# A change to a kernel

A Trainium2 kernel in raw Bass for eight cores. Each change is traced through the code before it is run; then its result is given, and at the end why.

## The inputs

From the reference program:

~~~python
kernel_name = 'mk_seq_preln_d1_jaxref_1024_f6c294'
def setup_inputs(seed: int = 0):
    np.random.seed(seed)
    _w = jnp.asarray
    def _L0_attn_setup():
        import jax, jax.numpy as jnp
        import numpy as np
        B, S, D, G = (2, 2048, 1024, 8)
        key = jax.random.key(seed)
        ks = jax.random.split(key, 7)
        w = 0.02
        return {'hidden_states': jax.random.normal(ks[0], (B, S, D), jnp.float32), 'Wq': jax.random.normal(ks[1], (D, D), jnp.float32) * w, 'bq': jax.random.normal(ks[2], (D,), jnp.float32) * w, 'Wk': jax.random.normal(ks[3], (D, D), jnp.float32) * w, 'bk': jax.random.normal(ks[4], (D,), jnp.float32) * w, 'Wv': jax.random.normal(ks[5], (D, D), jnp.float32) * w, 'bv': jax.random.normal(ks[6], (D,), jnp.float32) * w}
    _L0_attn_in = _L0_attn_setup()
    def _L0_ffn_setup():
        import jax, jax.numpy as jnp
        import numpy as np
        DIM = 1024
        def _reference_tuple_inner(x, W_r, W_k, W_v, mu_r, mu_k):
            B, T, C = x.shape
            x_prev = jnp.concatenate([jnp.zeros((B, 1, C), x.dtype), x[:, :-1, :]], axis=1)
            xr = mu_r * x + (1.0 - mu_r) * x_prev
            xk = mu_k * x + (1.0 - mu_k) * x_prev
            r = jax.nn.sigmoid(jnp.einsum('btc,dc->btd', xr, W_r))
            k = jnp.einsum('btc,dc->btd', xk, W_k)
            k_act = jnp.square(jax.nn.relu(k))
            out = r * jnp.einsum('btc,dc->btd', k_act, W_v)
            new_state = x[:, -1, :]
            return (out, new_state)
        key = jax.random.key(seed)
        ks = jax.random.split(key, 6)
        B, T, C = (8, 2048, DIM)
        x = jax.random.normal(ks[0], (B, T, C), dtype=jnp.float32)
        s = 1.0 / np.sqrt(C)
        W_r = jax.random.uniform(ks[1], (C, C), jnp.float32, -s, s)
        W_k = jax.random.uniform(ks[2], (C, C), jnp.float32, -s, s)
        W_v = jax.random.uniform(ks[3], (C, C), jnp.float32, -s, s)
        mu_r = jax.random.uniform(ks[4], (C,), jnp.float32)
        mu_k = jax.random.uniform(ks[5], (C,), jnp.float32)
        return {'x': x, 'W_r': W_r, 'W_k': W_k, 'W_v': W_v, 'mu_r': mu_r, 'mu_k': mu_k}
    _L0_ffn_in = _L0_ffn_setup()
    _d = {
        "L0_attn_hidden_states": _L0_attn_in["hidden_states"],
        "L0_attn_Wq": _L0_attn_in["Wq"],
        "L0_attn_bq": _L0_attn_in["bq"],
        "L0_attn_Wk": _L0_attn_in["Wk"],
        "L0_attn_bk": _L0_attn_in["bk"],
        "L0_attn_Wv": _L0_attn_in["Wv"],
        "L0_attn_bv": _L0_attn_in["bv"],
        "L0_ffn_W_r": _L0_ffn_in["W_r"],
        "L0_ffn_W_k": _L0_ffn_in["W_k"],
        "L0_ffn_W_v": _L0_ffn_in["W_v"],
        "L0_ffn_mu_r": _L0_ffn_in["mu_r"],
        "L0_ffn_mu_k": _L0_ffn_in["mu_k"],
    }
    _x0 = _d["L0_attn_hidden_states"]
    _d["L0_attn_hidden_states"] = jax.random.normal(jax.random.fold_in(jax.random.key(seed), 1), (4, 4096, 1024), dtype=_x0.dtype)
    del _x0
    return _d
~~~

## The kernel

This version passes the check below. Parts that the changes do not touch are left out, as marked.

~~~python
import numpy as np
import ml_dtypes
import concourse.bass as bass
import concourse.mybir as mybir
from concourse.bass_utils import run_bass_kernel_spmd
F32 = mybir.dt.float32
BF16 = mybir.dt.bfloat16
I32 = mybir.dt.int32
AF = mybir.ActivationFunctionType
OP = mybir.AluOpType
AX = mybir.AxisListType
D = 1024
T = 4096
NH = 8
EPS = 1e-5
W = 228
NSL = 9
NQ = W * NSL
GW = NH * W
NBLK = 4
KPB = 8
SEGS = NBLK * NSL
NIT = SEGS * KPB
NB = NIT // 4
F0 = (NBLK - 1) * NSL
NCH = 5
CW = 2 * W
XW = CW + 1
LAG = 10
RING = 6
SCORE_LIMIT = 60.0 * 32.0
BASE = 16512
CONST_BYTES = 4096
KV0 = BASE + CONST_BYTES
WK0 = KV0 + 65536
WV0 = WK0 + 16384
XNT0 = WV0 + 16384
# ... lines 38 to 47 left out
EG0 = CXO0 + 7296
MT0 = EG0 + 43776
assert MT0 + 912 <= 229376
def unit_plan():
    after = {}
    early = [("V", c, p) for c in (0, 1) for p in range(4)]
    early += [("Q", c, p) for c in (2, 3) for p in range(4)]
    early += [("K", c, p) for c in (2, 3) for p in range(4)]
    early += [("V", c, p) for c in (2, 3) for p in range(4)]
    for n, u in enumerate(early):
        after[2 * n + 1] = u
    for blk in (1, 2):
        c0 = 2 * blk + 2
        late = [(kind, c, p) for kind in "KV" for c in (c0, c0 + 1) for p in range(4)]
# ... lines 62 to 70 stand in the diff
    x_h = nc.dram_tensor("x", [T, D], F32, kind="ExternalInput")
    wq_h = nc.dram_tensor("wq", [256, 4096], F32, kind="ExternalInput")
    wk_h = nc.dram_tensor("wk", [256, 4096], F32, kind="ExternalInput")
    wv_h = nc.dram_tensor("wv", [256, 4096], F32, kind="ExternalInput")
    wf_h = [nc.dram_tensor(n, [D, D], F32, kind="ExternalInput") for n in ("wkT", "wrT", "wvT")]
    cvec_h = nc.dram_tensor("cvec", [128, 40], F32, kind="ExternalInput")
    bv_h = nc.dram_tensor("bvrow", [1, D], F32, kind="ExternalInput")
    ident_h = nc.dram_tensor("ident", [128, 128], BF16, kind="ExternalInput")
# ... lines 79 to 85 stand in the diff
        return nc.alloc_sbuf_tensor_at(name, [128, cols], dt, offset=off)
    c0 = [BASE]
    def const(name, cols, dt):
        size = cols * (2 if dt == BF16 else 4)
        t = at(name, cols, dt, c0[0])
        c0[0] += (size + 31) // 32 * 32
        assert c0[0] <= KV0
# ... lines 93 to 97 left out
    cvec = const("cvecsb", 40, F32)
# ... lines 99 to 114 left out
    kT = [at("kT%d" % i, NH * 1024, BF16, KV0 + 32768 * i) for i in range(2)]
    vN = [at("vN%d" % i, KPB * D, BF16, KV0 + 32768 * i + 16384) for i in range(2)]
    wk = at("wk", 8 * D, BF16, WK0)
    wv = at("wv", 8 * D, BF16, WV0)
    wq = at("wq", 8 * D, BF16, KV0 + 49152)
# ... lines 120 to 126 stand in the diff
    den = [at("den%d" % i, 4 * W, F32, DEN0 + 3648 * i) for i in range(2)]
    d1 = at("d1", 16 * W, BF16, D10)
    cxo = at("cxo", GW, F32, CXO0)
    eg = [at("eg%d" % i, 2 * GW, BF16, EG0 + 7296 * i) for i in range(RING)]
    mtree = at("mtree", W, F32, MT0)
    xs = [at("xs%d" % i, D, F32, A0 + 4096 * i) for i in range(8)]
    gram = [at("gram%d" % i, D, BF16, A0 + 16384 + 2048 * i) for i in range(2)]
# ... lines 134 to 144 stand in the diff
    diff = at("diff", 8 * CW, BF16, KV0 + 16 * CW)
    xk = at("xk", 8 * CW, BF16, KV0 + 32 * CW)
    xnm = at("xnm", 8 * XW, BF16, KV0 + 48 * CW)
    assert 64 * CW <= A0 - XNT0 and 48 * CW + 16 * XW <= 32768
    wvT = at("wvTs", 8 * D, BF16, KV0 + 32768)
    xr = at("xr", 8 * CW, BF16, QSL0)
    rsg = at("rsg", 8 * CW, BF16, DEN0)
    kact = at("kact", 8 * CW, BF16, D10)
    go = [at("go%d" % i, 2 * CW, F32, EG0 + 8 * CW * i) for i in range(4)]
    ps = nc.alloc_psum_tensor("ps", [128, 4096], F32)
    def bank(i, n=512):
        return ps[:, i * 512:i * 512 + n]
    def bank16(i):
        return ps[:, i * 512:(i + 1) * 512].bitcast(BF16)
    def ap(t, off, dims):
        return bass.AP(t, off, [[t.shape[1], 128]] + dims)
    def psap(off, dims):
        return bass.AP(ps, off, [[4096, 128]] + dims)
    def sem(name):
        return nc.alloc_semaphore("k_" + name)
    d_cst, d_bv, d_mini = sem("d_cst"), sem("d_bv"), sem("d_mini")
    d_xs = [sem("d_xs%d" % i) for i in range(8)]
# ... lines 167 to 180 stand in the diff
    s_lv, s_ra = sem("lnvar"), sem("rstda")
    s_bz, s_fr, s_pw, s_flag = sem("bvz"), sem("fr"), sem("pow"), sem("flag")
    s_fill, s_dr, s_half = sem("filled"), sem("drained"), sem("halffilled")
    s_qh, s_qc = sem("queryhalf"), sem("querycopy")
    s_cx, s_gd = sem("ctx"), sem("guard")
    s_d1, s_d2, s_dn, s_ln, s_rc = sem("d1"), sem("d2"), sem("den"), sem("ln"), sem("recip")
    s_pr, s_ea, s_ed = sem("prob"), sem("evact"), sem("evdve")
    s_xq, s_tr, s_st, s_sc, s_m2, s_va = (sem("xsquare"), sem("tree"), sem("sums"), sem("sumcopy"), sem("meansq"),
                                          sem("variance"))
    s_l2, s_r2, s_xc, s_c0, s_mu, s_h0 = (sem("lnvar2"), sem("rstd2"), sem("centred"), sem("column0"), sem("normed"),
                                          sem("halo"))
    s_df, s_mk, s_mr = sem("diff"), sem("mixk"), sem("mixr")
    s_ku, s_ru, s_vu = sem("kunit"), sem("runit"), sem("vunit")
    s_rl, s_sq, s_sg, s_tm, s_fin = sem("relu"), sem("square"), sem("sigm"), sem("gated"), sem("fin")
    start = [("T", t) for t in range(4)] + [("K", 0, 0), ("K", 0, 1)] + [("T", t) for t in range(4, 9)]
# ... lines 196 to 198 left out
    after = unit_plan()
    stream = list(start)
    for n in range(NIT):
        stream += [("S", n, 0), ("S", n, 1)] + ([after[n]] if n in after else [])
        if n == N_SUMS:
            stream.append(("ST",))
    use = {key: u for u, key in enumerate(stream)}
    pair_no = {key: k for k, key in enumerate(key for key in stream if key[0] in "KQV" and len(key) == 3)}
    last_of_chunk = {}
    for key in stream:
        if key[0] in "KQV" and len(key) == 3:
            last_of_chunk[key[1]] = use[key]
    norm_at, stats_at, root_at = {}, {}, {}
    for c, pair in PREP.items():
        for half, p in enumerate(pair):
            if p is None:
                continue
# ... lines 216 to 222 stand in the diff
        units += [("K", c, d) for d in range(8)] + [("R", c, d) for d in range(2)]
        units += [("A", c + 1, h) for h in range(2)] if c + 1 < NCH else []
        units += [("R", c, d) for d in range(2, 8)] + [("V", c, d) for d in range(8)]
    unit_bank = {key: (u % 4 if u < 10 else (u - 8) % 8) for u, key in enumerate(units)}
# ... lines 227 to 230 left out
    def bank_free(e, key):
        prior = bank_prior[key]
        if prior is None:
            if unit_bank[key] < 4:
                e.wait_ge(s_dr, len(stream))
            else:
                e.wait_ge(s_ea, SEGS)
                e.wait_ge(s_ed, SEGS)
# ... lines 239 to 242 left out
        elif prior[0] == "V":
            e.wait_ge(s_tm, 8 * prior[1] + prior[2] + 1)
# ... lines 245 to 248 left out
    def pe_program(e):
        def begin(key):
            u = use[key]
            if u >= 2:
                e.wait_ge(s_dr, u - 1)
            return 2 * (u % 2)
        def turn(t):
# ... lines 256 to 263 left out
            r.then_inc(s_fill, 1)
# ... lines 265 to 268 left out
        def inputs_ready(c):
            if c < 2:
                e.wait_ge(s_dr, use["T", 4 * c + 3] + 1)
# ... lines 272 to 292 left out
        def pair(kind, c, p):
# ... lines 294 to 296 left out
            unit(kind, c, 2 * p + 1, b + 1).then_inc(s_fill, 1)
        def mini_queries():
            b = begin(("QM",))
            e.wait_ge(s_dr, use["T", 8] + 1)
# ... lines 301 to 306 left out
            r.then_inc(s_fill, 1)
        def grams(a):
# ... lines 309 to 311 left out
            for i in range(8):
                o = b * 512 + i * 128
                for cj in range(8):
                    part = w[:, cj * D + i * 128:cj * D + i * 128 + 128]
                    r = e.matmul(ps[:, o:o + 128], part, part, start=(i % 4 == 0 and cj == 0),
                                 stop=(i % 4 == 3 and cj == 7), skip_group_check=True)
            r.then_inc(s_fill, 1)
        def gram_squares(a):
            b = begin(("GG", a))
            e.wait_ge(s_dr, use["G", a] + 1)
            for i in range(8):
                o = b * 512 + i * 128
                part = gram[a][:, i * 128:i * 128 + 128]
                r = e.matmul(ps[:, o:o + 128], part, part, start=(i % 4 == 0), stop=(i % 4 == 3),
                             skip_group_check=True)
            r.then_inc(s_fill, 1)
        def sum_squares():
            b = begin(("O",))
            e.wait_ge(s_fr, 4)
            e.matmul(bank(b, 32), ones[:], fr[:], start=True, stop=True).then_inc(s_fill, 1)
# ... lines 332 to 344 left out
        def scores(n, hf):
# ... lines 346 to 348 left out
            if hf == 0 and kk == 0:
                if s < 2:
                    e.wait_ge(s_qc, 8)
                else:
                    e.wait_ge(d_ql[s % 2], 16 * (s // 2))
                if s % NSL == 0:
                    e.wait_ge(s_dr, use["K", 2 * blk + 1, 3] + 1)
# ... lines 356 to 359 left out
            r.then_inc(s_fill, 1)
        def ctx(m, hf):
            s, kk = m // KPB, m % KPB
            blk = s // NSL
            src = eg[(m // 2) % RING]
            e.wait_ge(s_pr, m // 2 + 1)
            if s % NSL == 0 and hf == 0:
                e.wait_ge(s_dr, use["V", 2 * blk + kk // 4, kk % 4] + 1)
# ... lines 368 to 377 left out
            r.then_inc(s_cx, 1)
        def first_sums():
# ... lines 380 to 383 left out
            r.then_inc(s_fill, 1)
        for n in range(NIT):
# ... lines 386 to 403 left out
            if n in after:
                pair(*after[n])
            if n == N_SUMS:
                first_sums()
        def sums(c, h):
            bank_free(e, ("A", c, h))
            e.wait_ge(s_tr, 6 * c + (6 if h == 0 else 3))
            e.matmul(fbank(("A", c, h), width[c]), ones[:], srhs[:, h * CW:h * CW + width[c]],
                     start=True, stop=True).then_inc(s_st, 1)
        def product(key, w, xin):
            for cj in range(8):
                r = e.matmul(fbank(key, width[key[1]]), w[:, cj * D + key[2] * 128:cj * D + key[2] * 128 + 128],
                             xin[:, cj * CW:cj * CW + width[key[1]]], start=(cj == 0), stop=(cj == 7))
# ... lines 417 to 429 stand in the diff
        def v_u(c, d):
            if c == 0 and d == 0:
                e.wait_ge(d_fl[2], 16)
            e.wait_ge(s_sq, 8 * c + 8)
            bank_free(e, ("V", c, d))
            product(("V", c, d), wvT, kact).then_inc(s_vu, 1)
        for m in range(NIT - LAG, NIT):
            ctx(m, 0)
            ctx(m, 1)
            if m == NIT - 7:
# ... lines 440 to 443 left out
            if m == NIT - 5:
# ... lines 445 to 450 left out
        for c in range(1, NCH):
            for d in range(8):
                k_u(c, d)
            for d in range(8):
                r_u(c, d)
                if d == 1 and c + 1 < NCH:
# ... lines 457 to 460 left out
    def act_program(e):
        def cast(k):
            w = (wk, wq, wv)[k // 2]
            e.wait_ge(d_w[k], 16)
            e.activation(ap(w, 4 * D + (k % 2) * 512, [[D, 4], [1, 512]]),
                         ap(stage[k], 4 * 512, [[512, 4], [1, 512]]), AF.Copy).then_inc(s_wa, 1)
        def drain_of(key):
            u = use[key]
            e.wait_ge(s_fill, u + 1)
            return 2 * (u % 2)
# ... lines 471 to 478 stand in the diff
                h, o = (c // 2) % 2, ((c % 2) * 4 + i // 2) * D + (i % 2) * 512
# ... lines 480 to 489 stand in the diff
            r = unit_evict(kind, c, 2 * p, b)
            if kind == "Q":
                r.then_inc(s_qh, 1)
            drain_of((kind, c, p))
            unit_evict(kind, c, 2 * p + 1, b + 1).then_inc(s_dr, 1)
        cast_after = {("T", 3): 0, ("T", 8): 1, ("K", 0, 3): 2, ("K", 1, 3): 3, ("Q", 0, 1): 4, ("Q", 0, 3): 5}
# ... lines 496 to 499 left out
        for key in start:
            if key[0] == "T":
                b, t = drain_of(key), key[1]
                if t == 8:
                    e.activation(xq4[:], bank16(b)[:, 0:128], AF.Copy).then_inc(s_dr, 1)
                else:
                    e.activation(ap(xnT[t // 4], (t % 4) * 128, [[512, 8], [1, 128]]), bank16(b)[:, 0:1024],
                                 AF.Copy).then_inc(s_dr, 1)
            elif key[0] == "G":
                b = drain_of(key)
                e.activation(gram[key[1]][:], ps[:, b * 512:b * 512 + 1024], AF.Copy).then_inc(s_dr, 1)
            elif key[0] == "GG":
                b = drain_of(key)
                e.activation(gsq[key[1]][:], ps[:, b * 512:b * 512 + 1024], AF.Square).then_inc(s_dr, 1)
            elif key[0] == "O":
                b = drain_of(key)
                e.activation(frs[:], bank(b, 32), AF.Copy).then_inc(s_dr, 1)
            elif key[0] == "QM":
                b = drain_of(key)
                for i in range(8):
                    r = e.activation(qsm[:, i * 4:i * 4 + 4], ps[:, b * 512 + i * 4:b * 512 + i * 4 + 4],
                                     AF.Identity, bias=cvec[:, i:i + 1])
                r.then_inc(s_dr, 1)
            else:
                pair_evict(*key)
# ... lines 525 to 535 stand in the diff
            for h in range(2):
                e.wait_ge(s_st, 2 * (c - 1) + h + 1)
                e.activation(stc[:, h * CW:h * CW + width[c]], fbank(("A", c, h), width[c]), AF.Copy,
                             scale=1.0 / D).then_inc(s_sc, 1)
        def root_var(c):
            var, root = stc[:, CW:CW + width[c]], srhs[:, CW:CW + width[c]]
            e.wait_ge(s_va, c + 1)
            e.activation(var, var, AF.Ln, bias=epsb[:, 0:1]).then_inc(s_l2, 1)
            e.wait_ge(s_l2, c + 1)
            e.activation(root, var, AF.Exp, scale=-0.5).then_inc(s_r2, 1)
        def relu(c, d):
# ... lines 547 to 551 left out
            e.activation(kact[:, d * CW:d * CW + width[c]], fbank(("K", c, d), width[c]), AF.Relu).then_inc(s_rl, 1)
        def square(c, d):
            part = kact[:, d * CW:d * CW + width[c]]
            e.wait_ge(s_rl, 8 * c + d + 1)
            e.activation(part, part, AF.Square).then_inc(s_sq, 1)
        def sigm(c, d):
            e.wait_ge(s_ru, 8 * c + d + 1)
            if c:
                e.wait_ge(s_tm, 8 * c)
            else:
                e.wait_ge(s_rc, NB)
            e.activation(rsg[:, d * CW:d * CW + width[c]], fbank(("R", c, d), width[c]),
                         AF.Sigmoid).then_inc(s_sg, 1)
        def attention(safe):
            def exps(n, hf):
                u = use["S", n, hf]
                o = (n % 2) * GW + hf * 4 * W
                e.wait_ge(s_fill, u + 1)
                if safe:
                    e.wait_ge(s_gd, 2 * n + 2)
# ... lines 572 to 579 stand in the diff
                e.activation(eg[(n // 2) % RING][:, o:o + 4 * W], psap((u % 2) * 1024, [[512, 2], [1, 2 * W]]),
                             AF.Exp, scale=1.0 / 32.0).then_inc(s_dr, 1)
            def log_den(b):
                e.wait_ge(s_dn, b + 1)
# ... lines 584 to 589 left out
            def evacuate(s):
                e.wait_ge(s_cx, 2 * (KPB * s + KPB - 1) + 1)
                if 0 < s <= NSL:
                    e.wait_ge(d_cx, 16 * s)
                elif s:
                    e.wait_ge(d_ca, 16 * (s - NSL))
                e.activation(cxo[:, 0:4 * W], psap(2048, [[512, 2], [1, 2 * W]]), AF.Copy).then_inc(s_ea, 1)
            def roots(t):
                k = (t - 10) // 2
                e.wait_ge(s_mv, t + 3)
                e.activation(veps[:, 0:2], ap(mv, 2 * (t % 4) + 1, [[2, 2]]), AF.Ln,
                             bias=epsb[:, 0:1]).then_inc(s_lv, 1)
                e.wait_ge(s_lv, k + 1)
                e.activation(rstd[:, t % 4:t % 4 + 2], veps[:, 0:2], AF.Exp, scale=-0.5).then_inc(s_ra, 1)
            for n in range(NIT):
# ... lines 605 to 623 left out
                if n == N_SUMS:
                    drain = drain_of(("ST",))
                    e.activation(ap(stc, 0, [[CW, 2], [1, W]]), psap(drain * 512, [[512, 2], [1, W]]), AF.Copy,
                                 scale=1.0 / D).then_inc(s_dr, 1)
# ... lines 628 to 664 left out
    def dve_program(e):
        def stats(src, n, rows=128):
            sl = n % 4
            a, b = bn12[0:rows, sl * 12:sl * 12 + 6], bn12[0:rows, sl * 12 + 6:sl * 12 + 12]
            e.bn_stats(a, src[0:rows, 0:512]).then_inc(s_bn, 1)
            e.bn_stats(b, src[0:rows, 512:1024]).then_inc(s_bn, 1)
            e.wait_ge(s_bn, 2 * n + 2)
        def aggr(n, sl, rows=128):
            s4 = n % 4
            e.bn_aggr(mv[0:rows, sl * 2:sl * 2 + 2], bn12[0:rows, s4 * 12:s4 * 12 + 12]).then_inc(s_mv, 1)
        def norm(dst, src, sl, rows=128):
            e.tensor_scalar(dst[0:rows, :], src[0:rows, :], mv[0:rows, sl * 2:sl * 2 + 1],
                            rstd[0:rows, sl:sl + 1], op0=OP.subtract, op1=OP.mult).then_inc(s_xn, 1)
# ... lines 678 to 688 left out
        def first_norm(t):
            e.wait_ge(s_rs, t + 1)
            if t >= 2:
                e.wait_ge(s_dr, use["T", t - 2] + 1)
# ... lines 693 to 715 left out
        e.wait_ge(s_dr, use["T", 6] + 1)
# ... lines 717 to 720 left out
        e.tensor_tensor(fr[:, 16:24], cvec[:, 8:16], cvec[:, 8:16], op=OP.mult).then_inc(s_fr, 1)
        e.tensor_tensor(fr[:, 24:32], cvec[:, 0:8], cvec[:, 0:8], op=OP.mult).then_inc(s_fr, 1)
# ... lines 723 to 726 left out
        e.tensor_tensor(xt[1][:], xt[1][:], bvhi[:], op=OP.subtract).then_inc(s_bz, 1)
        e.tensor_scalar(bvz[:], bvhi[:], identf[:, 0:1], None, op0=OP.mult).then_inc(s_bz, 1)
        e.wait_ge(s_bz, 3)
        e.scalar_tensor_tensor(bvz[:], xt[1][:], identf[:, 1:2], bvz[:], op0=OP.mult, op1=OP.add).then_inc(s_bz, 1)
        def copy_query(i):
            if i % 2 == 0:
# ... lines 733 to 739 stand in the diff
        for i in range(4, 8):
            copy_query(i)
        cast(5)
        for k in range(2):
# ... lines 744 to 746 left out
        for k in range(2):
            e.wait_ge(s_rs, 10 + k)
            e.wait_ge(s_dr, use["T", 8 - k] + 1)
            norm(xn[k], xt[k], k)
        for a in range(2):
            e.wait_ge(s_dr, use["GG", a] + 1)
            e.tensor_reduce(fr[:, 8 * a:8 * a + 8], ap(gsq[a], 0, [[128, 8], [1, 128]]), axis=AX.X,
                            op=OP.add).then_inc(s_fr, 1)
        e.wait_ge(s_pw, 1)
        e.scalar_tensor_tensor(bnd[:, 0:16], frp[:, 0:16], 32.0, frp[:, 16:32],
                               op0=OP.mult, op1=OP.add).then_inc(s_fr, 1)
        e.wait_ge(s_fr, 5)
        e.tensor_tensor(bnd[:, 16:24], bnd[:, 0:8], bnd[:, 8:16], op=OP.mult).then_inc(s_fr, 1)
        e.wait_ge(s_fr, 6)
        e.tensor_reduce(bnd[:, 24:25], bnd[:, 16:24], axis=AX.X, op=OP.max).then_inc(s_fr, 1)
        e.wait_ge(s_fr, 7)
        e.tensor_scalar(flag[:, 0:1], bnd[:, 24:25], SCORE_LIMIT, None, op0=OP.is_gt).then_inc(s_flag, 1)
        def level(dst, a, b):
            e.tensor_tensor(dst, a, b, op=OP.add).then_inc(s_tr, 1)
        def square_tree(c):
            w = width[c]
            e.wait_ge(s_xq, c + 1)
            level(ap(xsq, 0, [[CW, 4], [1, w]]), ap(xsq, 0, [[CW, 4], [1, w]]), ap(xsq, 4 * CW, [[CW, 4], [1, w]]))
            e.wait_ge(s_tr, 6 * c + 1)
            level(ap(xsq, 0, [[CW, 2], [1, w]]), ap(xsq, 0, [[CW, 2], [1, w]]), ap(xsq, 2 * CW, [[CW, 2], [1, w]]))
            e.wait_ge(s_tr, 6 * c + 2)
            if c:
                e.wait_ge(s_mu, c)
# ... lines 775 to 783 stand in the diff
            level(srhs[:, 0:w], xsq[:, 0:w], xsq[:, CW:CW + w])
        def variance(c):
            w = width[c]
            if c:
                e.wait_ge(s_sc, 2 * c)
            else:
                e.wait_ge(s_dr, use["ST",] + 1)
            e.tensor_tensor(srhs[:, 0:w], stc[:, 0:w], stc[:, 0:w], op=OP.mult).then_inc(s_m2, 1)
            e.wait_ge(s_m2, c + 1)
            e.tensor_tensor(stc[:, CW:CW + w], stc[:, CW:CW + w], srhs[:, 0:w], op=OP.subtract).then_inc(s_va, 1)
# ... lines 794 to 800 stand in the diff
            if c == 0:
                e.memset(col0, 0.0).then_inc(s_c0, 1)
            else:
                e.wait_ge(s_mr, c)
                e.tensor_copy(col0, ap(xnm, width[c - 1], [[XW, 8]])).then_inc(s_c0, 1)
            e.wait_ge(s_c0, c + 1)
            e.wait_ge(s_r2, c + 1)
            e.wait_ge(s_xc, c + 1)
            e.tensor_tensor(ap(xnm, 1, [[XW, 8], [1, w]]), ap(xsq, 0, [[CW, 8], [1, w]]),
                            ap(srhs, CW, [[0, 8], [1, w]]), op=OP.mult).then_inc(s_mu, 1)
        def differ(c):
            w = width[c]
            e.wait_ge(s_mu, c + 1)
            if c == 0:
                row0 = ap(xnm, 1, [[XW, 8]])
                e.tensor_scalar(row0, row0, cvec[:, 32:33], None, op0=OP.mult).then_inc(s_h0, 1)
                e.wait_ge(s_h0, 1)
            e.tensor_tensor(ap(diff, 0, [[CW, 8], [1, w]]), ap(xnm, 1, [[XW, 8], [1, w]]),
                            ap(xnm, 0, [[XW, 8], [1, w]]), op=OP.subtract).then_inc(s_df, 1)
# ... lines 820 to 829 left out
        def mix_r(c):
            w = width[c]
# ... lines 832 to 834 left out
            else:
                e.wait_ge(s_fill, use["S", NIT - 1, 1] + 1)
            for g in range(8):
                r = e.scalar_tensor_tensor(xr[:, g * CW:g * CW + w], diff[:, g * CW:g * CW + w], cvec[:, 16 + g:17 + g],
                                           xnm[:, g * XW:g * XW + w], op0=OP.mult, op1=OP.add)
            r.then_inc(s_mr, 1)
        def gate(c, d):
# ... lines 842 to 856 stand in the diff
                e.wait_ge(s_fill, use["S", n, 1] + 1)
                if n:
                    e.wait_ge(s_gd, 2 * n)
                e.tensor_reduce(mtree[:], psap(0, [[1, W], [512, 4], [W, 2]]), axis=AX.XY,
                                op=OP.max).then_inc(s_gd, 1)
                e.wait_ge(s_gd, 2 * n + 1)
                e.tensor_tensor(both, both, ap(mtree, 0, [[0, 4], [0, 2], [1, W]]),
                                op=OP.subtract).then_inc(s_gd, 1)
            def sum1(b, h):
                q = 2 * b + h
                src = eg[q % RING]
                e.wait_ge(s_dr, use["S", 2 * q + 1, 1] + 1)
                if b:
                    e.wait_ge(s_dn, b)
                e.tensor_tensor(d1[:, h * 8 * W:(h + 1) * 8 * W], ap(src, 0, [[GW, 2], [1, 4 * W]]),
                                ap(src, 4 * W, [[GW, 2], [1, 4 * W]]), op=OP.add).then_inc(s_d1, 1)
            def sum23(b):
                e.wait_ge(s_d1, 2 * b + 2)
                e.tensor_tensor(ap(d1, 0, [[4 * W, 4], [1, 2 * W]]), ap(d1, 0, [[4 * W, 4], [1, 2 * W]]),
                                ap(d1, 2 * W, [[4 * W, 4], [1, 2 * W]]), op=OP.add).then_inc(s_d2, 1)
# ... lines 877 to 879 left out
                e.tensor_tensor(den[b % 2][:], ap(d1, 0, [[4 * W, 4], [1, W]]),
                                ap(d1, W, [[4 * W, 4], [1, W]]), op=OP.add).then_inc(s_dn, 1)
            def scale(b, h):
                q = 2 * b + h
                dst = ap(eg[q % RING], 0, [[GW, 2], [W, 8], [1, W]])
                e.wait_ge(s_rc, b + 1)
                e.tensor_tensor(dst, dst, ap(rr[b % 2], h * 2 * W, [[W, 2], [0, 8], [1, W]]),
                                op=OP.mult).then_inc(s_pr, 1)
            def evacuate(s):
                e.wait_ge(s_cx, 2 * (KPB * s + KPB - 1) + 2)
                if 0 < s <= NSL:
                    e.wait_ge(d_cx, 16 * s)
                elif s:
                    e.wait_ge(d_ca, 16 * (s - NSL))
                e.tensor_copy(cxo[:, 4 * W:8 * W], psap(3072, [[512, 2], [1, 2 * W]])).then_inc(s_ed, 1)
# ... lines 895 to 946 left out
        def channel_mix():
# ... lines 948 to 950 left out
            e.wait_ge(s_cx, 2 * NIT)
            e.wait_ge(d_ca, 16 * (SEGS - 1 - NSL))
            e.tensor_copy(cxo[:, 4 * W:8 * W], psap(3072, [[512, 2], [1, 2 * W]])).then_inc(s_ed, 1)
            normed(1)
            differ(1)
            for c in range(NCH):
                if c:
                    mix_r(c)
                    if c + 1 < NCH:
                        square_tree(c + 1)
                        sum_tree(c + 1)
                        variance(c + 1)
                        centre(c + 1)
                        normed(c + 1)
# ... lines 965 to 972 stand in the diff
        over = e.alloc_register("over_vector")
        e.reg_load(over, flag[0:1, 0:1])
        with e.If_eq(over, 0):
# ... lines 976 to 980 left out
    def pool_program(e):
        def rstd_of(k, n, sl, rows=128):
            e.wait_ge(s_mv, n + 1)
            e.tensor_scalar(veps[0:rows, sl:sl + 1], mv[0:rows, sl * 2 + 1:sl * 2 + 2], EPS, None,
                            op0=OP.add).then_inc(s_ve, 1)
            e.wait_ge(s_ve, k + 1)
            e.tensor_tensor(rstd[0:rows, sl:sl + 1], veps[0:rows, sl:sl + 1], mhalf[0:rows, 0:1],
                            op=OP.pow).then_inc(s_rs, 1)
# ... lines 989 to 992 left out
        for k in range(2):
            rstd_of(9 + k, 9 + k, k)
        e.wait_ge(s_dr, use["O",] + 1)
# ... lines 996 to 1002 stand in the diff
            e.wait_ge(s_ea, s + 1)
            e.wait_ge(s_ed, s + 1)
            if s == NSL:
# ... lines 1006 to 1038 stand in the diff
            if k >= 4:
                e.wait_ge(s_wd, k - 3)
                e.wait_ge(s_wa, k - 3)
            e.dma_start(stage[k][:], w.ap()[(k % 2) * 128:(k % 2) * 128 + 128, :]).then_inc(d_w[k], 16)
# ... lines 1043 to 1046 left out
        def turn_x(t):
            c = t // 4
            e.wait_ge(s_xn, t + 2)
            if t % 4 == 0:
# ... lines 1051 to 1102 stand in the diff
            e.dma_start(xs[t][:], x_rows[t * 128:(t + 1) * 128, :]).then_inc(d_xs[t], 16)
        load_half(0)
        for t in range(4, 8):
            e.dma_start(xs[t][:], x_rows[t * 128:(t + 1) * 128, :]).then_inc(d_xs[t], 16)
# ... lines 1107 to 1110 left out
        e.dma_start(xt[1][:], bass.AP(bv_h, 0, [[0, 128], [1, D]])).then_inc(d_bv, 16)
        load_half(4)
        load_half(5)
        e.wait_ge(s_xn, 9)
        load_x(8)
# ... lines 1116 to 1124 stand in the diff
        turn_x(9)
        for n in range(NIT):
            for t in norm_at.get(n, []):
                turn_x(t)
                turn_x(t + 1)
                if t + 2 < 32:
# ... lines 1131 to 1157 stand in the diff
        def _(e):
            sp_program(e)
        @block.gpsimd
        def _(e):
# ... lines 1162 to 1172 left out
def _in_maps(inputs):
# ... lines 1174 to 1178 left out
    cvec = np.zeros((128, 40), dtype=f32)
# ... lines 1180 to 1214 left out
~~~

## The check

Each version is built for the chip and then run in the instruction-level simulator with its race detector on. The run must end, and the outputs must be finite and agree with the reference within bounds. A version can fail by a data race, a semaphore race, a deadlock, NaN or inf, wrong values, a read of memory that it has not written, or a refusal by the build. The simulator fills memory that was never written with NaN and refuses most reads of bytes that still belong to an earlier tile.

## Change 1, to the kernel above

~~~diff
--- before.py
+++ after.py
@@ -62,9 +62,11 @@
         for n, u in enumerate(late):
             after[72 * blk + 4 * n + 1] = u
     return after
-N_LOAD, N_SQUARE, N_TREE, N_SUMS, N_VAR, N_ROOT = 238, 242, (243, 245), 250, 251, 254
+N_LOAD, N_SQUARE, N_TREE, N_SUMS, N_VAR, N_ROOT = 230, 242, (243, 245), 250, 251, 254
+N_STORE = 246
 N_CENTRE, N_NORM, N_DIFF, N_MIXK, N_LOAD1 = 255, 259, 263, (267, 271), 266
-N_SQUARE1, N_TREE1 = 277, (281, 285)
+N_SQUARE1, N_TREE1 = 280, (282, 286)
+N_WK, N_WR = (180, 184, 188, 192), (208, 212, 216, 220)
 PREP = {2: (None, 8), 3: (14, 19), 4: (56, 60), 5: (66, 78), 6: (123, 129), 7: (139, 147)}
 def build_nc():
     nc = bass.Bass("TRN2", target_bir_lowering=False)
@@ -79,7 +81,8 @@
     identf_h = nc.dram_tensor("identf", [128, 128], F32, kind="ExternalInput")
     xres_h = nc.dram_tensor("xres", [128, NSL * GW], F32, kind="ExternalInput")
     out_h = nc.dram_tensor("out", [128, NSL * GW], F32, kind="ExternalOutput")
-    qd = nc.dram_tensor("qd", [128, NH * NQ], BF16)
+    qd = nc.dram_tensor("qd", [128, NSL * GW], BF16)
+    ctxd = nc.dram_tensor("ctxd", [128, NSL * GW], F32)
     wfd = [nc.dram_tensor("wfd%d" % i, [D, D], BF16) for i in range(3)]
     x_rows = x_h.ap()
     def at(name, cols, dt, off):
@@ -120,7 +123,7 @@
     xnT = [at("xnT%d" % i, 8 * 512, BF16, XNT0 + 8192 * i) for i in range(2)]
     xn = [at("xn%d" % i, D, BF16, XN0 + 2048 * i) for i in range(2)]
     xt = [at("xt%d" % i, D, F32, XT0 + 4096 * i) for i in range(2)]
-    qst = [at("qst%d" % i, 512, BF16, KV0 + 32768 + 1024 * i) for i in range(16)]
+    qst = at("qst", 16 * 512, BF16, KV0 + 32768)
     bvz = at("bvz", D, BF16, BVZ0)
     qsl = at("qsl", 2 * GW, BF16, QSL0)
     rr = [at("rr%d" % i, 4 * W, BF16, RR0 + 1824 * i) for i in range(2)]
@@ -134,11 +137,11 @@
     gsq = [at("gsq%d" % i, D, F32, A0 + 24576 + 4096 * i) for i in range(2)]
     stage = [at("stage%d" % i, 8 * 512, F32, o) for i, o in enumerate(
         (EG0, EG0 + 16384, KV0 + 32768, KV0 + 16384, EG0, EG0 + 16384))]
-    qse = [at("qse%d" % i, 512, BF16, EG0 + 32768 + 1024 * i) for i in range(8)]
+    qse = at("qse", 8 * 512, BF16, EG0 + 32768)
     bvhi = at("bvhi", D, BF16, EG0 + 40960)
     wkT = at("wkTs", 8 * D, BF16, WK0)
     wrT = at("wrTs", 8 * D, BF16, WV0)
-    x1 = at("x1", 8 * CW, F32, XNT0)
+    x1 = [at("x1_%d" % c, 8 * CW, F32, o) for c, o in enumerate((XNT0, XNT0, EG0 + 32 * CW, EG0 + 64 * CW, XNT0))]
     xsq = at("xsq", 8 * CW, F32, XNT0 + 32 * CW)
     srhs = at("srhs", 2 * CW, F32, KV0)
     stc = at("stc", 2 * CW, F32, KV0 + 8 * CW)
@@ -167,14 +170,17 @@
     d_w = [sem("d_w%d" % i) for i in range(6)]
     d_x = [sem("d_x%d" % i) for i in range(2)]
     d_tr = [sem("d_tr%d" % i) for i in range(2)]
-    d_qe = [sem("d_qe%d" % i) for i in range(8)]
+    d_qe = [sem("d_qe%d" % i) for i in range(4)]
     d_qt = [sem("d_qt%d" % i) for i in range(2)]
     d_qm = sem("d_qm")
     d_ql = [sem("d_ql%d" % i) for i in range(2)]
-    d_cx, d_ca, d_in, d_x1 = sem("d_cx"), sem("d_ca"), sem("d_in"), sem("d_xload")
+    d_cx, d_ca, d_o1 = sem("d_cx"), sem("d_ca"), sem("d_o1")
+    d_xr = [sem("d_xr%d" % i) for i in range(2)]
+    d_x1 = [sem("d_xload%d" % i) for i in range(2)]
     d_wf = [sem("d_wf%d" % i) for i in range(3)]
     d_fl = [sem("d_fl%d" % i) for i in range(3)]
     d_oa = [sem("d_oa%d" % i) for i in range(4)]
+    d_o0 = [sem("d_o0_%d" % i) for i in range(4)]
     d_of = sem("d_of")
     s_one, s_bn, s_mv, s_ve, s_rs = sem("ones"), sem("bn"), sem("mv"), sem("veps"), sem("rstd")
     s_xn, s_wd, s_wa = sem("xn"), sem("wcastd"), sem("wcasta")
@@ -216,7 +222,7 @@
             stats_at[p], root_at[p + 1], norm_at[p + 2] = [4 * c + 2 * half], [4 * c + 2 * half], [4 * c + 2 * half]
     slices = [[0]] + [[2 * c - 1, 2 * c] for c in range(1, NCH)]
     width = [W * len(sl) for sl in slices]
-    loaded = [16 * sum(len(sl) for sl in slices[:c + 1]) for c in range(NCH)]
+    loaded = [16 * sum(len(sl) for sl in slices[c % 2:c + 1:2]) for c in range(NCH)]
     units = [("A", 1, 0), ("A", 1, 1)] + [("K", 0, d) for d in range(8)]
     units += [("R", 0, d) for d in range(8)] + [("V", 0, d) for d in range(8)]
     for c in range(1, NCH):
@@ -417,13 +423,13 @@
             return r
         def k_u(c, d):
             if c == 0 and d == 0:
-                e.wait_ge(d_fl[0], 16)
+                e.wait_ge(d_fl[0], 64)
             e.wait_ge(s_mk, c + 1)
             bank_free(e, ("K", c, d))
             product(("K", c, d), wkT, xk).then_inc(s_ku, 1)
         def r_u(c, d):
             if c == 0 and d == 0:
-                e.wait_ge(d_fl[1], 16)
+                e.wait_ge(d_fl[1], 64)
             e.wait_ge(s_mr, c + 1)
             bank_free(e, ("R", c, d))
             product(("R", c, d), wrT, xr).then_inc(s_ru, 1)
@@ -471,8 +477,8 @@
         def unit_evict(kind, c, i, b):
             if kind == "K":
                 if c == 2 and i == 0:
-                    e.wait_ge(d_qt[0], 128)
-                    e.wait_ge(d_qt[1], 128)
+                    e.wait_ge(d_qt[0], 192)
+                    e.wait_ge(d_qt[1], 192)
                 h, o = (c // 2) % 2, i * 1024 + (c % 2) * 512
                 return e.activation(kT[h][:, o:o + 512], bank(b), AF.Identity, bias=cvec[:, 8 + i:9 + i])
             if kind == "V":
@@ -480,10 +486,11 @@
                 return e.activation(vN[h][:, o:o + 512], bank(b), AF.Copy)
             if c < 2:
                 if c == 1:
-                    e.wait_ge(d_qe[i], 16)
+                    e.wait_ge(d_qe[i // 2], 48)
                     e.wait_ge(s_qc, i + 1)
-                return e.activation(qse[i][:], bank(b), AF.Identity, bias=cvec[:, i:i + 1])
-            return e.activation(qst[8 * (c - 2) + i][:], bank(b), AF.Identity, bias=cvec[:, i:i + 1])
+                return e.activation(qse[:, i * 512:(i + 1) * 512], bank(b), AF.Identity, bias=cvec[:, i:i + 1])
+            o = (8 * (c - 2) + i) * 512
+            return e.activation(qst[:, o:o + 512], bank(b), AF.Identity, bias=cvec[:, i:i + 1])
         def pair_evict(kind, c, p):
             b = 2 * (use[kind, c, p] % 2)
             e.wait_ge(s_half, pair_no[kind, c, p] + 1)
@@ -525,11 +532,11 @@
             if key in cast_after:
                 cast(cast_after[key])
         def square_x1(c):
-            e.wait_ge(d_x1, loaded[c])
+            e.wait_ge(d_x1[c % 2], loaded[c])
             if c:
                 e.wait_ge(s_mu, c)
             view = [[CW, 8], [1, width[c]]]
-            e.activation(ap(xsq, 0, view), ap(x1, 0, view), AF.Square).then_inc(s_xq, 1)
+            e.activation(ap(xsq, 0, view), ap(x1[c], 0, view), AF.Square).then_inc(s_xq, 1)
         def copy_sums(c):
             e.wait_ge(s_xc, c)
             e.wait_ge(s_mu, c)
@@ -572,8 +579,8 @@
                 if n == 0:
                     e.wait_ge(s_wd, 6)
                 elif n == 8:
-                    for i in range(8):
-                        e.wait_ge(d_qe[i], 32)
+                    for p in range(4):
+                        e.wait_ge(d_qe[p], 96)
                     e.wait_ge(s_bz, 4)
                 if n >= 2 * RING:
                     e.wait_ge(s_cx, 2 * (n - 2 * RING) + 2)
@@ -733,7 +740,7 @@
                 e.wait_ge(s_qh, i // 2 + 1)
             else:
                 e.wait_ge(s_dr, use["Q", 0, i // 2] + 1)
-            e.tensor_copy(ap(qsl, i * W, [[GW, 2], [1, W]]), ap(qse[i], 0, [[W, 2], [1, W]])).then_inc(s_qc, 1)
+            e.tensor_copy(ap(qsl, i * W, [[GW, 2], [1, W]]), ap(qse, i * 512, [[W, 2], [1, W]])).then_inc(s_qc, 1)
         for i in range(4):
             copy_query(i)
         cast(4)
@@ -775,9 +782,9 @@
             level(srhs[:, CW:CW + w], xsq[:, 0:w], xsq[:, CW:CW + w])
         def sum_tree(c):
             w = width[c]
-            e.wait_ge(d_x1, loaded[c])
+            e.wait_ge(d_x1[c % 2], loaded[c])
             e.wait_ge(s_tr, 6 * c + 3)
-            level(ap(xsq, 0, [[CW, 4], [1, w]]), ap(x1, 0, [[CW, 4], [1, w]]), ap(x1, 4 * CW, [[CW, 4], [1, w]]))
+            level(ap(xsq, 0, [[CW, 4], [1, w]]), ap(x1[c], 0, [[CW, 4], [1, w]]), ap(x1[c], 4 * CW, [[CW, 4], [1, w]]))
             e.wait_ge(s_tr, 6 * c + 4)
             level(ap(xsq, 0, [[CW, 2], [1, w]]), ap(xsq, 0, [[CW, 2], [1, w]]), ap(xsq, 2 * CW, [[CW, 2], [1, w]]))
             e.wait_ge(s_tr, 6 * c + 5)
@@ -794,7 +801,7 @@
         def centre(c):
             view = [[CW, 8], [1, width[c]]]
             e.wait_ge(s_tr, 6 * c + 6)
-            e.tensor_tensor(ap(xsq, 0, view), ap(x1, 0, view), ap(stc, 0, [[0, 8], [1, width[c]]]),
+            e.tensor_tensor(ap(xsq, 0, view), ap(x1[c], 0, view), ap(stc, 0, [[0, 8], [1, width[c]]]),
                             op=OP.subtract).then_inc(s_xc, 1)
         def normed(c):
             w, col0 = width[c], ap(xnm, 0, [[XW, 8]])
@@ -842,15 +849,17 @@
             n = len(slices[c])
             e.wait_ge(s_vu, 8 * c + d + 1)
             e.wait_ge(s_sg, 8 * c + d + 1)
-            if c:
-                e.wait_ge(d_oa[d // 2], 16 * c)
+            if c == 1:
+                e.wait_ge(d_o0[d // 2], 16)
+            elif c:
+                e.wait_ge(d_oa[d // 2], 16 * (c - 1))
             e.tensor_tensor(ap(go[d // 2], (d % 2) * W, [[2 * W, n], [1, W]]),
                             psap(unit_bank["V", c, d] * 512, [[W, n], [1, W]]),
                             ap(rsg, d * CW, [[W, n], [1, W]]), op=OP.mult).then_inc(s_tm, 1)
-        def add_last(d):
-            c, part = NCH - 1, ap(go[d // 2], (d % 2) * W, [[2 * W, 2], [1, W]])
+        def add_x1(c, d):
+            part = ap(go[d // 2], (d % 2) * W, [[2 * W, 2], [1, W]])
             e.wait_ge(s_tm, 8 * c + d + 1)
-            e.tensor_tensor(part, part, ap(x1, d * CW, [[W, 2], [1, W]]), op=OP.add).then_inc(s_fin, 1)
+            e.tensor_tensor(part, part, ap(x1[c], d * CW, [[W, 2], [1, W]]), op=OP.add).then_inc(s_fin, 1)
         def attention(safe):
             def guard(n):
                 both = psap(0, [[512, 4], [W, 2], [1, W]])
@@ -965,8 +974,8 @@
                         differ(c + 1)
                 for d in range(8):
                     gate(c, d)
-                    if c == NCH - 1:
-                        add_last(d)
+                    if c:
+                        add_x1(c, d)
                     if c + 1 < NCH and d < 4:
                         mix_k(c + 1, (2 * d, 2 * d + 1))
         e.wait_ge(s_flag, 1)
@@ -996,7 +1005,7 @@
         e.tensor_tensor(frp[:], frs[:], expo[:], op=OP.pow).then_inc(s_pw, 1)
         e.wait_ge(s_dr, use["QM",] + 1)
         with nc.allow_non_contiguous_dma(reason="eight bytes a head, once"):
-            e.dma_start(bass.AP(qd, 2048, [[NH * NQ, 128], [NQ, 8], [1, 4]]),
+            e.dma_start(bass.AP(qd, (NSL - 1) * GW + W - 4, [[NSL * GW, 128], [W, 8], [1, 4]]),
                         ap(qsm, 0, [[4, 8], [1, 4]])).then_inc(d_qm, 16)
         def add_ctx(s):
             sl = s % NSL
@@ -1006,33 +1015,35 @@
                 e.wait_ge(d_cx, 16 * NSL)
             else:
                 e.wait_ge(d_ca, 16 * (s - NSL))
-            if s >= F0:
-                e.wait_ge(d_in, 16 * (s - F0 + 1))
-            e.dma_start(out_h.ap()[:, sl * GW:(sl + 1) * GW], cxo[:], accum_op=OP.add).then_inc(d_ca, 16)
-        def add_rows(f):
-            if f:
-                e.wait_ge(d_in, 16 * f)
-            e.dma_start(out_h.ap()[:, f * GW:(f + 1) * GW], xres_h.ap()[:, f * GW:(f + 1) * GW],
-                        accum_op=OP.add).then_inc(d_in, 16)
-        def add_out(c, k):
-            sl = slices[c]
-            e.wait_ge(s_tm, 8 * c + 2 * k + 2)
-            e.dma_start(bass.AP(out_h, sl[0] * GW + 2 * k * W, [[NSL * GW, 128], [GW, len(sl)], [1, 2 * W]]),
-                        ap(go[k], 0, [[2 * W, len(sl)], [1, 2 * W]]), accum_op=OP.add).then_inc(d_oa[k], 16)
+            e.dma_start(ctxd.ap()[:, sl * GW:(sl + 1) * GW], cxo[:], accum_op=OP.add).then_inc(d_ca, 16)
+        def add_rest(c):
+            e.wait_ge(d_xr[c % 2], loaded[c])
+            e.wait_ge(d_ca, 16 * (F0 - NSL + slices[c][-1] + 1))
+            for k, sl in enumerate(slices[c]):
+                e.dma_start(ap(x1[c], k * W, [[CW, 8], [1, W]]), bass.AP(ctxd, sl * GW, [[NSL * GW, 128], [W, 8], [1, W]]),
+                            accum_op=OP.add).then_inc(d_x1[c % 2], 16)
+        def add_out(k):
+            e.wait_ge(s_tm, 2 * k + 2)
+            e.wait_ge(d_o1, 16)
+            e.dma_start(out_h.ap()[:, 2 * k * W:2 * k * W + 2 * W], go[k][:, 0:2 * W],
+                        accum_op=OP.add).then_inc(d_o0[k], 16)
         for s in range(NSL, SEGS):
             add_ctx(s)
             if s < NSL + 12:
                 wi, r4 = (s - NSL) // 4, (s - NSL) % 4
                 e.dma_start(wfd[wi].ap()[r4 * 256:(r4 + 1) * 256, :],
                             wf_h[wi].ap()[r4 * 256:(r4 + 1) * 256, :]).then_inc(d_wf[wi], 16)
-            if 2 * NSL < s <= 3 * NSL:
-                add_rows(s - 2 * NSL - 1)
-        for c in range(NCH - 1):
-            for k in range(4):
-                add_out(c, k)
-        e.wait_ge(d_ca, 16 * (SEGS - NSL))
+            if s == F0 + 1:
+                add_rest(0)
+            if s == F0 + 5:
+                add_rest(1)
+        add_rest(2)
         for k in range(4):
-            e.wait_ge(d_oa[k], 16 * (NCH - 1))
+            add_out(k)
+        add_rest(3)
+        add_rest(4)
+        for k in range(4):
+            e.wait_ge(d_o0[k], 16)
     def sp_program(e):
         def load_half(k):
             w = (wk_h, wq_h, wv_h)[k // 2]
@@ -1051,52 +1062,65 @@
                 e.wait_ge(s_fill, last_of_chunk[c - 2] + 1)
             e.dma_start_transpose(ap(xnT[c % 2], (t % 4) * 128, [[512, 8], [1, 128]]),
                                   xn[t % 2][:]).then_inc(d_tr[c % 2], 16)
-        def store_q(c, i):
-            if i % 2 == 0:
-                e.wait_ge(s_qh, 4 * c + i // 2 + 1)
-            else:
-                e.wait_ge(s_dr, use["Q", c, i // 2] + 1)
-            src = qse[i] if c < 2 else qst[8 * (c - 2) + i]
-            e.dma_start(bass.AP(qd, i * NQ + c * 512, [[NH * NQ, 128], [1, 512]]),
-                        src[:]).then_inc(d_qe[i] if c < 2 else d_qt[c - 2], 16)
+        def store_q(c, p):
+            e.wait_ge(s_dr, use["Q", c, p] + 1)
+            src, o = (qse, 2 * p * 512) if c < 2 else (qst, (8 * (c - 2) + 2 * p) * 512)
+            for sl in range(512 * c // W, (512 * c + 511) // W + 1):
+                lo, hi = max(sl * W, 512 * c), min(sl * W + W, 512 * c + 512)
+                e.dma_start(bass.AP(qd, sl * GW + 2 * p * W + lo - sl * W, [[NSL * GW, 128], [W, 2], [1, hi - lo]]),
+                            ap(src, o + lo - 512 * c, [[512, 2], [1, hi - lo]])
+                            ).then_inc(d_qe[p] if c < 2 else d_qt[c - 2], 16)
         def load_q(s):
             sl = s % NSL
             if s < NSL:
                 c = min(3, (sl * W + W - 1) // 512)
                 if c < 2:
-                    for i in range(8):
-                        e.wait_ge(d_qe[i], 16 * (c + 1))
+                    for p in range(4):
+                        e.wait_ge(d_qe[p], 48 * (c + 1))
                 else:
                     for k in range(c - 1):
-                        e.wait_ge(d_qt[k], 128)
+                        e.wait_ge(d_qt[k], 192)
                 if s == NSL - 1:
                     e.wait_ge(d_qm, 16)
             if s >= 2:
                 e.wait_ge(s_fill, use["S", KPB * (s - 2) + KPB - 1, 1] + 1)
-            e.dma_start(qsl[:, (s % 2) * GW:(s % 2) * GW + GW], bass.AP(qd, sl * W, [[NH * NQ, 128], [NQ, 8], [1, W]])
-                        ).then_inc(d_ql[s % 2], 16)
+            e.dma_start(qsl[:, (s % 2) * GW:(s % 2) * GW + GW], qd.ap()[:, sl * GW:(sl + 1) * GW]).then_inc(d_ql[s % 2], 16)
         def store_ctx(s):
             e.wait_ge(s_ea, s + 1)
             e.wait_ge(s_ed, s + 1)
-            e.dma_start(out_h.ap()[:, s * GW:(s + 1) * GW], cxo[:]).then_inc(d_cx, 16)
-        def load_x1(c):
+            e.dma_start(ctxd.ap()[:, s * GW:(s + 1) * GW], cxo[:]).then_inc(d_cx, 16)
+        def load_rest(c):
             if c == 0:
                 e.wait_ge(s_fill, last_of_chunk[7] + 1)
                 e.wait_ge(s_xn, 33)
-            else:
-                e.wait_ge(s_xc, c)
-            e.wait_ge(d_ca, 16 * (F0 - NSL + slices[c][-1] + 1))
+            elif c == 1:
+                e.wait_ge(s_xc, 1)
+                e.wait_ge(d_o1, 16)
+            elif c < 4:
+                e.wait_ge(s_cx, 2 * NIT)
+            else:
+                e.wait_ge(s_fin, 8)
             for k, sl in enumerate(slices[c]):
-                e.dma_start(ap(x1, k * W, [[CW, 8], [1, W]]), bass.AP(out_h, sl * GW, [[NSL * GW, 128], [W, 8], [1, W]])
-                            ).then_inc(d_x1, 16)
+                e.dma_start(ap(x1[c], k * W, [[CW, 8], [1, W]]), bass.AP(xres_h, sl * GW, [[NSL * GW, 128], [W, 8], [1, W]])
+                            ).then_inc(d_xr[c % 2], 16)
+        def store_first():
+            e.wait_ge(d_x1[0], loaded[0])
+            e.dma_start(bass.AP(out_h, 0, [[NSL * GW, 128], [W, 8], [1, W]]),
+                        ap(x1[0], 0, [[CW, 8], [1, W]])).then_inc(d_o1, 16)
+        def store_out(c, k):
+            sl = slices[c]
+            e.wait_ge(s_fin, 8 * (c - 1) + 2 * k + 2)
+            e.dma_start(bass.AP(out_h, sl[0] * GW + 2 * k * W, [[NSL * GW, 128], [GW, 2], [1, 2 * W]]),
+                        ap(go[k], 0, [[2 * W, 2], [1, 2 * W]])).then_inc(d_oa[k], 16)
         def store_last(d):
-            e.wait_ge(s_fin, d + 1)
+            e.wait_ge(s_fin, 8 * (NCH - 2) + d + 1)
             e.dma_start(bass.AP(out_h, slices[-1][0] * GW + d * W, [[NSL * GW, 128], [GW, 2], [1, W]]),
                         ap(go[d // 2], (d % 2) * W, [[2 * W, 2], [1, W]])).then_inc(d_of, 16)
-        def load_wf(wi, dst):
+        def load_wf(wi, dst, r4, count=1):
             e.wait_ge(d_wf[wi], 64)
-            e.dma_start(ap(dst, 0, [[D, 8], [1, D]]),
-                        wfd[wi].ap().rearrange("(cj p) d -> p cj d", p=128)).then_inc(d_fl[wi], 16)
+            e.dma_start(ap(dst, 2 * r4 * D, [[D, 2 * count], [1, D]]),
+                        wfd[wi].ap()[r4 * 256:(r4 + count) * 256, :].rearrange("(cj p) d -> p cj d", p=128)
+                        ).then_inc(d_fl[wi], 16)
         for dst, src in ((cvec, cvec_h), (ident, ident_h), (identf, identf_h)):
             e.dma_start(dst[:], src.ap()).then_inc(d_cst, 16)
         for t in range(4):
@@ -1116,9 +1140,9 @@
         e.wait_ge(s_bz, 4)
         load_x(9)
         for c in range(2):
-            for i in range(8):
-                store_q(c, i)
-                if c == 1 and i == 1:
+            for p in range(4):
+                store_q(c, p)
+                if c == 1 and p == 0:
                     load_x(10)
                     load_x(11)
         turn_x(8)
@@ -1131,27 +1155,38 @@
                     load_x(t + 2)
                     load_x(t + 3)
             if n in after and after[n][0] == "Q":
-                for i in (0, 1):
-                    store_q(after[n][1], 2 * after[n][2] + i)
+                store_q(after[n][1], after[n][2])
             s = n // KPB
             if n % KPB == KPB - 1 and s + 2 < SEGS:
                 load_q(s + 2)
             m = n - LAG
             if m >= 0 and m % KPB == KPB - 1 and m // KPB < NSL:
                 store_ctx(m // KPB)
-            if n == 224:
-                load_wf(0, wkT)
-                load_wf(1, wrT)
+            if n in N_WK:
+                e.wait_ge(s_fill, use["K", 7, 3] + 1)
+                load_wf(0, wkT, N_WK.index(n))
+            if n in N_WR:
+                e.wait_ge(s_fill, last_of_chunk[7] + 1)
+                load_wf(1, wrT, N_WR.index(n))
             if n == N_LOAD:
-                load_x1(0)
+                load_rest(0)
+            if n == N_STORE:
+                store_first()
             if n == N_LOAD1:
-                load_x1(1)
+                load_rest(1)
         e.wait_ge(s_fill, use["S", NIT - 1, 1] + 1)
-        load_wf(2, wvT)
-        for c in range(2, NCH):
-            load_x1(c)
+        load_wf(2, wvT, 0, 4)
+        load_rest(2)
+        load_rest(3)
+        for c in range(1, NCH - 1):
+            for k in range(4):
+                store_out(c, k)
+            if c == 1:
+                load_rest(4)
         for d in range(8):
             store_last(d)
+        for k in range(4):
+            e.wait_ge(d_oa[k], 16 * (NCH - 2))
         e.wait_ge(d_of, 128)
     with nc.Block() as block:
         @block.sync
~~~

### Trace

1. The hunks, in order:
- Schedule constants: N_LOAD 230, new N_STORE, N_WK and N_WR, N_SQUARE1 280, N_TREE1 (282, 286).
- DRAM `qd` becomes slice-major; new DRAM `ctxd`.
- `qst` and `qse` become single tensors.
- `x1` becomes five views: XNT0 for c = 0, 1, 4; EG0 + 32·CW for 2; EG0 + 64·CW for 3.
- Semaphores: `d_qe` ×4, `d_xr` ×2, `d_x1` ×2, `d_o1`, `d_o0` ×4; `d_in` goes. `loaded` counts by parity.
- PE waits `d_fl[0]` and `d_fl[1]` at 64; ACT and DVE follow the new query counts and `x1[c]`.
- `add_last` becomes `add_x1` for every c ≥ 1.
- Pool: `add_ctx` into `ctxd`, `add_rest` accumulating into `x1[c]`, `add_out` for slice 0 only.
- SP: `store_q` per pair, `load_rest`, `store_first`, `store_out`, weights in quarters.

2. Queries. `for sl in range(512 * c // W, (512 * c + 511) // W + 1)`: c=0 gives slices 0..2, c=1 2..4, c=2 4..6, c=3 6..8, so three DMAs each. `d_qe[p]` gains 48 per chunk and `d_qt[k]` 4·48 = 192, as every wait says. Pieces: 228, 228, 56; 172, 228, 112; 116, 228, 168; 60, 228, 224. Slice 8 therefore has columns 0..223, and the mini store at `(NSL - 1) * GW + W - 4` fills 224..227. Every `qd` byte is written before its load.

3. Can a wait for 48 on `d_qe[p]` be met by chunk 1's stores? `store_q(1, p)` waits for `use["Q", 1, p]` drained, and ACT passed its 48 wait before that eviction. No. `load_q(2)`: (684-1)//512 = 1, wait 96. `load_q(4)` at n=23 needs `d_qt[0]` 192; Q chunk 2 falls at n = 17..23, and its store comes earlier in that iteration. `load_q(6)` at 39 needs chunk 3, stored at n = 25..31. K chunk 2 waits 192 on both before it overwrites `qst`.

4. Weights. Late units of blk 2 start at 145, step 4: K,7,3 at 173, last V at 205. `load_wf(0, ...)` at 180..192 waits for the K,7,3 fill before overwriting `wk`; wrT waits for `last_of_chunk[7]`. `2 * r4 * D` with two columns covers rows r4·256 onwards; four parts give 64. wvT is one DMA with count 4, and its wait stays 16. Closed.

5. `x1` space. Each is 8·456·4 = 14592 bytes = 32·CW. `go` fills EG0..+14592, `x1[2]` +14592..29184, `x1[3]` +29184..43776 = MT0. No overlap. Do c=2, 3 land on live `eg` bytes? `load_rest` waits `s_cx, 2 * NIT`, after every context product, and `sum1` and `scale` precede those products. Not live.

6. XNT0 reuse. `load_rest(0)` waits for chunk 7's last unit and `s_xn` 33, so `xnT` is dead; 14592 < 16384. `load_rest(1)` waits `s_xc` 1 (after square, tree and centre of c=0) and `d_o1` (`store_first` has read it). `load_rest(4)` waits `s_fin` 8, the eighth `add_x1(1, d)`; x1[1]'s other readers come earlier on that chain. All readers are covered.

7. Parity counts. `loaded`: c=0 16; c=1 32; c=2 (1+2)·16 = 48; c=3 64; c=4 80. Could c=4 fill `d_xr[0]` early for the wait of 48? `s_fin` 8 follows DVE's `square_tree(2)`, hence `square_x1(2)`, which waits for `d_x1[0]` 48, hence `add_rest(2)` has passed. Could `load_rest(3)` meet `add_rest(1)`'s 32? `evacuate(34)` needs `d_ca` 16·25, that is `add_ctx(33)`, which Pool issues after `add_rest(1)`. Segment 35's first context must follow that evacuation of the same PSUM banks; its wait is left out. `load_rest(3)` waits for the last context, so the order holds.

8. `d_x1` consumers. `store_first` waits 16, and SP issues `load_rest(2)` only later. `square_x1(1)` and `sum_tree(1)` wait 32; `add_rest(3)` follows `add_out(3)`, needing `s_tm` 8 from `gate(0, ...)`, after `normed(1)`. Each wait has one meaning.

9. Does `add_rest` read finished context? c=0 waits `d_ca` 16·(18+0+1) = 304, contexts 9..27, so slice 0's fourth addition is complete. c=1 336 (..29), c=4 16·27, all. The next `add_ctx` waits on the previous one, so counts are not mixed. The Trainium skill's DMA page says an accumulating DMA needs earlier accesses of its bytes waited for; `d_xr` at `loaded[c]` covers the rows load, and the two accumulates of one chunk write disjoint columns. Accumulation is issued from GpSimd, the engine that page requires, in F32 without a cast.

10. Deadlock in the Pool queue? `add_rest(0)` follows `add_ctx(28)`. Segment 28 ends at m=231, PE step 241; ACT squares at 242. ACT's exact evacuation line is left out, so the tightness there cannot be fully settled; both evacuations wait only for step 241's contexts. `add_rest(1)` follows `add_ctx(32)`, step 273, before square 280; `load_rest(1)` at 266 needs centre at 255 and the store at 246. `store_first` needs only `add_rest(0)`.

11. Tail deadlock? `add_rest(2)` needs no gate. `add_rest(3)` needs `gate(0)`, but `square_x1(3)` already waits `s_mu` 3, from `normed(3 - 1)` in DVE trip c=1, after `gate(0)`. `add_rest(4)` needs `s_fin` 8, from trip c=1; `normed(3)` runs in trip 2. No new cycle.

12. Output. Slice 0: `store_first` then `add_out`, which waits `d_o1` and `s_tm`. `gate(1)` waits `d_o0` 16, `gate(c)` `d_oa` 16·(c-1): c=2 16, c=4 48, matching three `store_out` rounds. `store_out(c, k)` waits `s_fin` 8(c-1)+2k+2; `store_last` 24+d+1. Slices 1..6, then 7 and 8, are each written once; `x1[c]` = rows + context supplies the residual. Removing `add_rows` loses no term. Final waits cover `d_oa`, `d_of` and `d_o0`.

13. The riskiest new access is the reuse of XNT0 with parity-shared counters; `s_fin` 8, `s_xc` 1 and `d_o1` close it. The remaining doubt is the unseen evacuation line near steps 241 and 242. No fault was found, so the forecast is that the run completes with matching values.

Verdict before the run: it passes the check (chance of passing: 83 in 100).

### Result

The version passed the check. It also gave the right result on a Trainium2 chip.

## Why change 1 passed

A near version failed with a semaphore race:

~~~text
SemaphoreRace: Pool (I-706) waits for semaphore $132 k_d_xr >= 80, which can be met by SP (I-475) (incremented it to 64), SP (I-476) (incremented it to 80) and also by SP (I-478) (incremented it to 96), SP (I-479) (incremented it to 112): on hardware the wait may pass after either.
~~~

From that version to this one (the hunks that bear on the fault; 4 others are left out):

~~~diff
--- before.py
+++ after.py
@@ -175,8 +175,11 @@
     d_qm = sem("d_qm")
     d_ql = [sem("d_ql%d" % i) for i in range(2)]
-    d_cx, d_ca, d_xr, d_x1, d_o1 = sem("d_cx"), sem("d_ca"), sem("d_xr"), sem("d_xload"), sem("d_o1")
+    d_cx, d_ca, d_o1 = sem("d_cx"), sem("d_ca"), sem("d_o1")
+    d_xr = [sem("d_xr%d" % i) for i in range(2)]
+    d_x1 = [sem("d_xload%d" % i) for i in range(2)]
     d_wf = [sem("d_wf%d" % i) for i in range(3)]
     d_fl = [sem("d_fl%d" % i) for i in range(3)]
     d_oa = [sem("d_oa%d" % i) for i in range(4)]
+    d_o0 = [sem("d_o0_%d" % i) for i in range(4)]
     d_of = sem("d_of")
     s_one, s_bn, s_mv, s_ve, s_rs = sem("ones"), sem("bn"), sem("mv"), sem("veps"), sem("rstd")
@@ -220,5 +223,5 @@
     slices = [[0]] + [[2 * c - 1, 2 * c] for c in range(1, NCH)]
     width = [W * len(sl) for sl in slices]
-    loaded = [16 * sum(len(sl) for sl in slices[:c + 1]) for c in range(NCH)]
+    loaded = [16 * sum(len(sl) for sl in slices[c % 2:c + 1:2]) for c in range(NCH)]
     units = [("A", 1, 0), ("A", 1, 1)] + [("K", 0, d) for d in range(8)]
     units += [("R", 0, d) for d in range(8)] + [("V", 0, d) for d in range(8)]
@@ -530,5 +533,5 @@
                 cast(cast_after[key])
         def square_x1(c):
-            e.wait_ge(d_x1, loaded[c])
+            e.wait_ge(d_x1[c % 2], loaded[c])
             if c:
                 e.wait_ge(s_mu, c)
@@ -1013,14 +1018,14 @@
             e.dma_start(ctxd.ap()[:, sl * GW:(sl + 1) * GW], cxo[:], accum_op=OP.add).then_inc(d_ca, 16)
         def add_rest(c):
-            e.wait_ge(d_xr, loaded[c])
+            e.wait_ge(d_xr[c % 2], loaded[c])
             e.wait_ge(d_ca, 16 * (F0 - NSL + slices[c][-1] + 1))
             for k, sl in enumerate(slices[c]):
                 e.dma_start(ap(x1[c], k * W, [[CW, 8], [1, W]]), bass.AP(ctxd, sl * GW, [[NSL * GW, 128], [W, 8], [1, W]]),
-                            accum_op=OP.add).then_inc(d_x1, 16)
+                            accum_op=OP.add).then_inc(d_x1[c % 2], 16)
         def add_out(k):
             e.wait_ge(s_tm, 2 * k + 2)
             e.wait_ge(d_o1, 16)
             e.dma_start(out_h.ap()[:, 2 * k * W:2 * k * W + 2 * W], go[k][:, 0:2 * W],
-                        accum_op=OP.add).then_inc(d_oa[k], 16)
+                        accum_op=OP.add).then_inc(d_o0[k], 16)
         for s in range(NSL, SEGS):
             add_ctx(s)
@@ -1098,7 +1103,7 @@
             for k, sl in enumerate(slices[c]):
                 e.dma_start(ap(x1[c], k * W, [[CW, 8], [1, W]]), bass.AP(xres_h, sl * GW, [[NSL * GW, 128], [W, 8], [1, W]])
-                            ).then_inc(d_xr, 16)
+                            ).then_inc(d_xr[c % 2], 16)
         def store_first():
-            e.wait_ge(d_x1, loaded[0])
+            e.wait_ge(d_x1[0], loaded[0])
             e.dma_start(bass.AP(out_h, 0, [[NSL * GW, 128], [W, 8], [1, W]]),
                         ap(x1[0], 0, [[CW, 8], [1, W]])).then_inc(d_o1, 16)
~~~

The place most easily broken is the rows counter behind `add_rest(2)`. `load_rest(2)` and `load_rest(3)` are issued back to back on SP, and both may start at `s_cx, 2 * NIT`. In the near version every chunk raised one `d_xr`, and `loaded` ran 16, 48, 80, 112, 144. Pool's wait for 80 was meant for chunk 2. The message gives increments to 64 and 80, which by `loaded` are chunk 2's two DMAs, and to 96 and 112, which are chunk 3's. The DMA page states the rule: completion is not FIFO per issuing engine, and two DMAs in flight that share a semaphore can fill each other's count. `add_rest(2)` could then accumulate into `x1[2]` before its rows had landed.

`d_xr[c % 2]` with `loaded` summed over `slices[c % 2:c + 1:2]` gives 16, 32, 48, 64, 80, so chunks 2 and 3 count apart. Chunks 2 and 4 still share `d_xr[0]`, but `load_rest(4)` waits `s_fin` 8, which lies behind `square_tree(2)`, `square_x1(2)` and its `d_x1[0]` wait of 48, hence behind `add_rest(2)`. Chunk 3 cannot meet chunk 1's 32: `load_rest(3)` waits for all contexts, and Pool issues `add_rest(1)` before `add_ctx(33)`.

The trace in hindsight. Step 7 decided it, with step 8 for `d_x1`: 16, 32, 48, 64, 80 recount correctly, and the `s_fin` 8 chain keeps chunk 4 out of chunk 2's wait. The trace never set chunk 2 against chunk 3, the near version's pair, because the split names separate them. Step 10 is false in one clause: the evacuations of segment 28 do not wait only for step 241's contexts, since both `evacuate` functions also wait `d_ca` at `16 * (s - NSL)`, here 304. `add_ctx(27)` brings that count, and Pool issues it before `add_rest(0)`, so it adds no cycle. Step 9's "fourth addition" is slice 0's fourth contribution: one `store_ctx` and three `add_ctx`. Step 7's use of the PSUM evacuation before segment 35's contexts, and step 10's evacuation near steps 241 and 242, rested on left-out lines. The passing run settles that step 10's feared deadlock does not occur in the simulator, and the chip result gives the same for the run made there.

To carry over. When loads for several chunks raise one cumulative semaphore, check whether a later chunk's DMA can be in flight before the earlier chunk's wait has passed and before the increments which that wait counts have arrived; with the counter split by parity, find the wait that holds each chunk c + 2 behind chunk c's consumer, or behind the increments which that consumer's wait counts.
